# A change to a kernel

A Trainium2 kernel in raw Bass. Each change is traced through the code before it is run; then its result is given, and at the end why.

## The inputs

From the reference program:

~~~python
kernel_name = 'mk_adj_ffn_d1_adj_r2_4bbfc5'
~~~

The reference program's inputs, by name, type and shape:

~~~text
x: float32 [10000, 128]
adj: float32 [10000, 10000]
L0_gnn_item_feat: float32 [10000, 128]
L0_gnn_W_item: float32 [128, 128]
L0_gnn_b_item: float32 [128]
L0_gnn_W_user: float32 [128, 128]
L0_gnn_b_user: float32 [128]
L0_ffn_gate_w: float32 [128, 8]
L0_ffn_gate_b: float32 [8]
L0_ffn_w1: float32 [8, 128, 512]
L0_ffn_b1: float32 [8, 512]
L0_ffn_w2: float32 [8, 512, 128]
L0_ffn_b2: float32 [8, 128]
~~~

## The kernel

This version passes the check below. Parts that the changes do not touch are left out, as marked.

~~~python
from contextlib import ExitStack
import concourse.bass as bass
from concourse import mybir
ALU = mybir.AluOpType
ACT = mybir.ActivationFunctionType
AX = mybir.AxisListType
F32 = mybir.dt.float32
F32R = mybir.dt.float32r
U32 = mybir.dt.uint32
HID = 128
USERS = 10000
ITEMS = 10000
TILES = 4
TP = 125
BLOCK = TILES * TP
BLOCKS = USERS // BLOCK
FULL = ITEMS // 128
REM = ITEMS - FULL * 128
CHUNKS = FULL + 1
SIZES = [4] * 19 + [3]
# ... lines 21 to 29 stand in the diff
assert sum(SIZES) == CHUNKS and GMAX <= 4 and BLOCKS * BLOCK == USERS
EXPERTS = 8
FF = 512
FC = FF // 128
CAP = -(-5 * USERS // (4 * EXPERTS))
SLOT_P = 98
UNIT = 4 * SLOT_P
UNITS_E = -(-CAP // UNIT)
SLOTS_E = UNITS_E * UNIT
SLOTS = EXPERTS * SLOTS_E
UNITS = EXPERTS * UNITS_E
RUN = 14
RUNS = SLOTS_E // RUN
EDGE = EXPERTS * RUN
assert SLOTS_E % RUN == 0 and max(RUNS, EDGE) <= TP
BODY = 2 * UNITS_E
LAG_IN, LAG_MID, LAG_Y, LAG_OUT = 1, 2, 3, 5
REC = 132
# ... lines 48 to 52 left out
W2 = FC * HID + FC + 1
COLS = {}
_at = 0
for _name, _n in (("ident", 128), ("tri", TP), ("rev", TILES * EXPERTS), ("tok", 2 * TILES),
                  ("w_user", HID), ("gate_w", EXPERTS), ("gate_b", TILES * EXPERTS),
                  ("run_at", 1), ("run_no", EXPERTS), ("edge_of", EXPERTS),
                  ("starts", RUNS), ("edge_no", 1), ("edge_at", 1), ("b_user", 1)):
# ... lines 60 to 62 left out
def build(nc, adj_m, adj_r, items_t, x, consts, item_consts, w1, w2, rec_d, out):
    ctx = ExitStack()
    with ctx:
        def sb(name, shape, dt=F32):
            return ctx.enter_context(nc.sbuf_tensor(name, shape, dt))
        def sem(name):
            return ctx.enter_context(nc.semaphore(name))
        cst = sb("cst", [128, NCONST])
        def const(name, rows=128):
            a, b = COLS[name]
# ... lines 73 to 92 stand in the diff
        st = sb("st", [TP, TILES, 6])
        mv = sb("mv", [TP, TILES, 2])
        ve = sb("ve", [TP, TILES])
        xst = sb("xst", [TP, TILES, 6])
        xmv = sb("xmv", [TP, TILES, 2])
        xve = sb("xve", [TP, TILES])
        xrs = sb("xrs", [TP, TILES])
# ... lines 100 to 110 left out
        run = sb("run", [TP, TILES, EXPERTS])
# ... lines 112 to 114 left out
        drop = sb("drop", [TP, TILES])
        slotf = sb("slotf", [TP, TILES])
        slot = sb("slot", [TP, 2, TILES], U32)
        tok = sb("tok", [TP, 2, TILES])
        kept_out = sb("kept_out", [TP, 2, TILES], U32)
        over = sb("over", [TP, TILES])
        cut = sb("cut", [TP, EXPERTS])
# ... lines 122 to 134 stand in the diff
            n = 1
            for s in shape:
                n *= s
            a = tail_at[0]
            tail_at[0] += ring * n
            assert tail_at[0] <= RAW * GMAX * BLOCK
            v = rawf[0:rows, a:a + ring * n]
# ... lines 142 to 152 stand in the diff
        yneg = xb[0:SLOT_P, 1, :, :].rearrange("p j d -> p (j d)").unsqueeze(1)
        ymask = rows[0:SLOT_P, :, :].rearrange("p j d -> p (j d)").unsqueeze(1)
        yout = tail(SLOT_P, 2, 4, HID)
        toki = sb("toki", [SLOT_P, BODY, 4], U32)
        bank = [ctx.enter_context(nc.psum_tensor(f"bank{i}", [128, 512], F32)) for i in range(8)]
        acc = bank[0:2]
        ps_gnn, ps_x, ps_g, ps_h0, ps_h1 = bank[2:7]
# ... lines 160 to 162 left out
        ps_h = [ps_h0, ps_h1]
        ps_mid, ps_in, ps_y, ps_out = bank[0:4], bank[4], bank[5], bank[6]
        consts_loaded = sem("consts_loaded")
# ... lines 166 to 175 left out
        h_product = sem("h_product")
        h_biased = sem("h_biased")
        h_hi_ready = sem("h_hi_ready")
        h_lo_ready = sem("h_lo_ready")
        raw_loaded = [sem(f"raw_loaded{i}") for i in range(RAW)]
        hi_ready = sem("hi_ready")
        lo_ready = sem("lo_ready")
        hi_used = sem("hi_used")
        lo_used = sem("lo_used")
        x_loaded = [sem(f"x_loaded{i}") for i in range(2)]
# ... lines 186 to 194 left out
        x1_ready = sem("x1_ready")
# ... lines 196 to 204 left out
        run_ready = sem("run_ready")
        count_done = sem("count_done")
        slots_ready = sem("slots_ready")
        dve_chain = sem("dve_chain")
# ... lines 209 to 229 left out
        class Chain:
            def __init__(self, eng, s, per):
                self.eng, self.s, self.per, self.n, self.base = eng, s, per, 0, 0
            def round(self, r):
                assert self.n in (0, self.per), (self.n, self.per)
                self.n, self.base = 0, r * self.per
# ... lines 236 to 241 left out
        def blocks(eng, body):
            for i in range(PEEL // 2):
                for q in range(2):
                    body(i, q)
            with eng.Fori(PEEL // 2, BLOCKS // 2 - 1) as i:
                for q in range(2):
                    body(i, q)
            for q in range(2):
                body(BLOCKS // 2 - 1, q)
        def steps(eng, step):
            for k in range(BODY):
                step(0, k, k)
            with eng.Fori(1, UNITS // BODY) as i:
                for k in range(BODY):
                    step(i, k, None)
            for s in range(UNITS, UNITS + LAG_OUT):
                step(s // BODY, s % BODY, s)
        def has(at, lag):
# ... lines 260 to 265 stand in the diff
        def wait_on_dve(dve, s, n):
            dve.wait_ge(s, n)
            nc.vector.memset(carrier_dve[:, :], 0.0)
        def wait_on_pool(pool, s, n, cell=0):
            pool.wait_ge(s, n)
            return nc.gpsimd.tensor_tensor(carrier_pool[:, cell:cell + 1], ones[:, 0:1], ones[:, 0:1], ALU.add)
# ... lines 272 to 296 stand in the diff
                    adj_b = adj_m[b] if fixed else adj_m[bass.ds(b, 1), :, :].rearrange("o p n -> (o p) n")
                    sp.dma_start(raw[:, g % RAW, 0:n], adj_b[:, a:a + n],
                                 max_dma_last_dim=16384).then_inc(raw_loaded[g % RAW], 16)
                    if last:
                        rem_b = adj_r[b] if fixed else adj_r[bass.ds(b, 1), :, :].rearrange("o p n -> (o p) n")
# ... lines 302 to 318 stand in the diff
                    sp.wait_ge(yT_ready, (e - 1) * UNITS_E)
                w1_e = w1[bass.ds(e, 1), :, :].rearrange("o p n -> (o p) n")
                w2_e = w2[bass.ds(e, 1), :, :].rearrange("o p n -> (o p) n")
                sp.dma_start(wb1[:, slot_, :], w1_e).then_inc(weights_loaded[slot_], 16)
                sp.dma_start(wb2[:, slot_, :], w2_e).then_inc(weights_loaded[slot_], 16)
            rec_units = rec_d.rearrange("(r j) c -> r (j c)", j=4)
            def load_rec(q, k, wait):
                if wait:
                    sp.wait_ge(toki_ready, q - BODY + 1)
                    sp.wait_ge(yout_ready, q - BODY + 1)
                sp.dma_start(recq[:, k, :, :].rearrange("p j c -> p (j c)"),
# ... lines 330 to 335 stand in the diff
            for k in range(BODY):
                if k == 2:
                    load_weights(1, 1, False)
                load_rec(k, k, False)
            with sp.Fori(1, UNITS // BODY) as i:
                for k in range(BODY):
                    if k % UNITS_E == 2:
                        load_weights(i * 2 + k // UNITS_E, k // UNITS_E, True)
                    load_rec(i * BODY + k, k, True)
            for q in range(2):
                sp.wait_ge(passed_on[q], BLOCKS // 2 * TILES * 16)
            for k in range(2):
# ... lines 348 to 369 stand in the diff
                    act.wait_ge(gnn_turned, n)
                nc.scalar.activation(gnn[:, 0:BLOCK], acc[q][:, 0:BLOCK], ACT.Identity,
                                     bias=const("b_user")).then_inc(gnn_ready, 1)
            def normalize_x(b, q):
                act.wait_ge(x_norm, b + 1)
                if not isinstance(b, int) or b > 1:
                    act.wait_ge(x2_turned, b - 1)
                for j in range(TILES):
                    last = nc.scalar.activation(rows[:, j, :], xb[:, q, j, :], ACT.Identity,
                                                scale=xrs[:, j:j + 1], bias=xnb[:, j:j + 1])
                last.then_inc(xl_ready, 1)
            def take_xl(b):
                act.wait_ge(xl_turned, b + 1)
                if not isinstance(b, int) or b > 1:
                    act.wait_ge(logits_done, b - 1)
                nc.scalar.copy(colsT[:, :], ps_x[:, 0:BLOCK]).then_inc(xlT_ready, 1)
            def normalize_x1(n, q):
                act.wait_ge(norm_ready, n + 1)
                if not isinstance(n, int) or n < BLOCKS - 1:
                    act.wait_ge(xl_turned, n + 2)
                for j in range(TILES):
                    last = nc.scalar.activation(rows[:, j, :], rec[:, q, j, 0:HID], ACT.Identity,
                                                scale=rec[:, q, j, C_RSTD:C_RSTD + 1],
                                                bias=rec[:, q, j, C_NB:C_NB + 1])
                last.then_inc(x2_ready, 1)
            def take_x2(n):
                act.wait_ge(x2_turned, n + 1)
                if not isinstance(n, int) or n < BLOCKS - 1:
                    act.wait_ge(users_done, n + 2)
                nc.scalar.copy(colsT[:, :], ps_x[:, 0:BLOCK]).then_inc(x2T_ready, 1)
# ... lines 400 to 402 left out
            def body(i, q):
                b = i * 2 + q
                fixed = isinstance(b, int)
                for g in range(GROUPS):
                    high(b, g)
                    if fixed and b == 0 and g + 1 < GROUPS:
                        h_high(g + 1)
                    if g == 4 and (not fixed or b > 0):
                        take_gnn(b - 1, 1 - q)
                    if g == 6:
# ... lines 413 to 424 stand in the diff
            exps(BLOCKS - 2)
            normalize_x1(BLOCKS - 1, 1)
            take_x2(BLOCKS - 1)
            exps(BLOCKS - 1)
            def bias_of(k, lag, col):
                return wb2[:, (k - lag) // UNITS_E % 2, FC * HID + col:FC * HID + col + 1]
            def step(i, k, at):
                s = i * BODY + k
                if has(at, 0) and k % UNITS_E == 0:
# ... lines 434 to 437 left out
                    nc.scalar.copy(w1_hi[:, k // UNITS_E, :], wb1[:, k // UNITS_E, :]).then_inc(w1_hi_ready, 1)
                if has(at, LAG_IN):
# ... lines 440 to 442 left out
                    nc.scalar.copy(x2q_hi[:, (k - LAG_IN) % 2, :], ps_in[:, 0:UNIT]).then_inc(x2q_hi_ready, 1)
# ... lines 444 to 452 left out
                if has(at, LAG_MID):
                    if at is None or at - LAG_MID >= 2:
                        act.wait_ge(y_done, s - 3)
                    for f in range(FC):
                        act.wait_ge(mid_done, (s - 2) * FC + f + 1)
                        nc.scalar.activation(hm[:, (k - LAG_MID) % 2, f, :], ps_mid[f][:, 0:UNIT], ACT.Relu,
                                             bias=bias_of(k, LAG_MID, f)).then_inc(hm_ready, 1)
                if has(at, LAG_Y):
# ... lines 461 to 463 left out
                    nc.scalar.activation(yT[(k - LAG_Y) % 2], ps_y[:, 0:UNIT], ACT.Identity,
# ... lines 465 to 467 left out
        def _(dve):
            v = nc.vector
            chain = Chain(dve, dve_chain, 21)
            x_chain = Chain(dve, x_chain_done, 2)
            x1_chain = Chain(dve, x1_chain_done, 2)
            unused_chain = Chain(dve, dve_unused_chain, 9)
            rev = const("rev", TP).rearrange("p (j e) -> p j e", j=TILES)
            gate_b = const("gate_b", TP).rearrange("p (j e) -> p j e", j=TILES)
            def each(t):
# ... lines 477 to 509 stand in the diff
                own_chain.did(last)
                wait_on_dve(dve, own_chain.s, own_chain.base + own_chain.n)
                for j in range(TILES):
                    last = v.bn_aggr(means[:, j, :], stats[:, j, :])
                own_chain.link(last)
                v.tensor_scalar(out_var[:, :].unsqueeze(2), means[:, :, 1:2], EPS, None,
                                ALU.add).then_inc(done, 1)
            def x_variance(i, q):
                b = i * 2 + q
                x_chain.round(b)
                dve.wait_ge(x_loaded[q], (i + 1) * 32)
                variance(xb[:, q, :, :], xst, xmv, xve, x_chain, x_var)
            def x_offset(b):
                dve.wait_ge(x_rstd, b + 1)
                if not isinstance(b, int) or b > 0:
                    dve.wait_ge(xl_ready, b)
                v.scalar_tensor_tensor(out=xnb[:, :].unsqueeze(2), in0=xmv[:, :, 0:1], scalar=-1.0,
# ... lines 527 to 533 stand in the diff
                    dve.wait_ge(passed_on[q], pairs * (TILES * 16))
# ... lines 535 to 540 stand in the diff
                dve.wait_ge(rstd_ready, n + 1)
                v.scalar_tensor_tensor(out=rec[:, q, :, C_NB:C_NB + 1], in0=mv[:, :, 0:1], scalar=-1.0,
                                       in1=rec[:, q, :, C_RSTD:C_RSTD + 1], op0=ALU.mult,
                                       op1=ALU.mult).then_inc(norm_ready, 1)
            def choose(n):
                chain.round(n)
                dve.wait_ge(logits_done, n + 1)
                chain.link(v.tensor_tensor(lg[:, :, :], ps_logit, gate_b, ALU.add))
# ... lines 549 to 554 stand in the diff
                chain.link(v.tensor_reduce(best[:, :], wmask[:, :, :], AX.X, ALU.max))
                chain.link(v.tensor_tensor(oh[:, :, :], rev, each(best), ALU.is_equal))
                chain.did(v.tensor_copy(run[:, 0, :], oh[:, 0, :]))
                chain.link(v.tensor_tensor(run[:, 1, :], oh[:, 0, :], oh[:, 1, :], ALU.add))
                chain.link(v.tensor_tensor(run[:, 2, :], run[:, 1, :], oh[:, 2, :], ALU.add))
                v.tensor_tensor(run[:, 3, :], run[:, 2, :], oh[:, 3, :], ALU.add).then_inc(run_ready, 1)
            def find_unused():
                dve.wait_ge(total_done, 1)
                unused_chain.round(0)
                unused_chain.link(v.tensor_scalar(cut[:, :], ps_total, float(CAP), None, ALU.min))
                unused_chain.did(v.tensor_scalar(used[:, :], cut[0:RUNS, :], const("run_at", RUNS), BEYOND,
                                                 ALU.is_gt, ALU.mult))
                unused_chain.link(v.tensor_tensor(cut_of[:, :], cut[0:EDGE, :], const("edge_of", EDGE), ALU.mult))
                unused_chain.link(v.tensor_reduce(edge[:, :], cut_of[:, :], AX.X, ALU.add))
# ... lines 569 to 574 stand in the diff
                                                 ALU.mult, ALU.add))
                unused_chain.link(v.tensor_scalar(edge_slot[:, :], runs_begun[:, :], float(RUN),
                                                  const("edge_at", EDGE), ALU.mult, ALU.add))
                unused_chain.link(v.tensor_tensor(taken[:, :], edge[:, :], edge_no[:, :], ALU.is_gt))
                v.scalar_tensor_tensor(out=clear_edge[:, :], in0=taken[:, :], scalar=BEYOND,
                                       in1=edge_slot[:, :], op0=ALU.mult, op1=ALU.add).then_inc(clear_edge_ready, 1)
            def assign(n, q):
                dve.wait_ge(count_done, n + 1)
                dve.wait_ge(run_ready, n + 1)
                chain.link(v.tensor_tensor(place[:, :, :], run[:, :, :],
# ... lines 585 to 590 stand in the diff
                chain.did(v.tensor_tensor(counts[:, :], counts[:, :], run[:, 3, :], ALU.add))
                dve.wait_ge(exp_done, n + 1)
                chain.did(v.tensor_reduce(exs[:, :], ex[:, :, :], AX.X, ALU.add))
                chain.link(v.tensor_copy(rec[:, q, :, C_TOK:C_TOK + 1], tok[:, 0, :].unsqueeze(2)))
                chain.did(v.scalar_tensor_tensor(out=drop[:, :], in0=pos1[:, :], scalar=0.5, in1=over[:, :],
                                                 op0=ALU.is_lt, op1=ALU.max))
                chain.did(v.tensor_tensor(slotf[:, :], base[:, :], pos1[:, :], ALU.add))
                chain.link(v.reciprocal(rec[:, q, :, C_GATE:C_GATE + 1], exs[:, :].unsqueeze(2)))
# ... lines 599 to 602 left out
            def body(i, q):
                b = i * 2 + q
                fixed = isinstance(b, int)
                for g in range(GROUPS):
                    low(b, g)
                    if fixed and b == 0 and g + 1 < GROUPS:
                        h_low(g + 1)
                    if fixed and b == 0 and g + 2 < GROUPS:
                        h_bias(g + 2)
                    if g == 1:
# ... lines 613 to 631 stand in the diff
            dve.wait_ge(consts_loaded, 32)
            v.tensor_copy(tok[:, :, :].rearrange("p a j -> p (a j)"), const("tok", TP)).then_inc(set_up, 1)
            dve.wait_ge(set_up, 4)
            h_bias(0)
            h_low(0)
            h_bias(1)
# ... lines 638 to 648 stand in the diff
                    e = k // UNITS_E
                    dve.wait_ge(w1_hi_ready, i * 2 + e + 1)
                    v.tensor_tensor(w1_lo[:, e, :], wb1[:, e, :], w1_hi[:, e, :].bitcast(F32),
                                    ALU.subtract).then_inc(w1_lo_ready, 1)
                if has(at, LAG_IN):
                    u = (k - LAG_IN) % 2
                    dve.wait_ge(x2q_hi_ready, s)
                    v.tensor_tensor(x2q_lo[:, u, :], ps_in[:, 0:UNIT], x2q_hi[:, u, :].bitcast(F32),
                                    ALU.subtract).then_inc(x2q_lo_ready, 1)
# ... lines 658 to 683 left out
        def _(pool):
            p = nc.gpsimd
            def x_scale(b):
                pool.wait_ge(x_var, b + 1)
                if not isinstance(b, int) or b > 0:
                    pool.wait_ge(xl_ready, b)
                p.tensor_tensor(xrs[:, :], xve[:, :], neghalf[:, :], ALU.pow).then_inc(x_rstd, 1)
            def x1_scale(n, q):
                pool.wait_ge(var_ready, n + 1)
                p.tensor_tensor(rec[:, q, :, C_RSTD:C_RSTD + 1], ve[:, :].unsqueeze(2),
                                neghalf[:, :].unsqueeze(2), ALU.pow).then_inc(rstd_ready, 1)
            def scatter(m, q):
                wait_on_pool(pool, slots_ready, m + 1, q)
                for j in range(TILES):
                    p.indirect_dma_start(rec_d, bass.IndirectOffsetOnAxis(ap=slot[:, q, j:j + 1], axis=0),
                                         rec[:, q, j, :], None, bounds_check=SLOTS - 1,
                                         oob_is_err=False).then_inc(scattered[q], 16)
                for j in range(TILES):
                    p.indirect_dma_start(out, bass.IndirectOffsetOnAxis(ap=kept_out[:, q, j:j + 1], axis=0),
# ... lines 703 to 709 stand in the diff
                pool.wait_ge(clear_edge_ready, 1)
                p.indirect_dma_start(rec_d, bass.IndirectOffsetOnAxis(ap=clear_edge[:, :], axis=0),
                                     zeros[0:EDGE, 0:REC], None, bounds_check=SLOTS - 1,
                                     oob_is_err=False).then_inc(edges_cleared, 16)
            def clear_slots():
                pool.wait_ge(clear_runs_ready, 1)
                for e in range(EXPERTS):
                    p.indirect_dma_start(rec_d.rearrange("(n r) c -> n (r c)", r=RUN),
                                         bass.IndirectOffsetOnAxis(ap=clear_runs[:, e:e + 1], axis=0),
                                         zeros[0:RUNS, :], None, bounds_check=SLOTS // RUN - 1,
                                         oob_is_err=False).then_inc(runs_cleared, 16)
            def body(i, q):
                b = i * 2 + q
                fixed = isinstance(b, int)
                if not fixed or b > 1:
                    scatter(b - 2, q)
# ... lines 726 to 748 stand in the diff
            scatter(BLOCKS - 2, 0)
            scatter(BLOCKS - 1, 1)
            def step(i, k, at):
                n = i * BODY + (k - LAG_OUT)
                if has(at, LAG_OUT):
                    pool.wait_ge(toki_ready, n + 1)
# ... lines 755 to 760 left out
                if has(at, LAG_OUT):
                    for j in range(4):
                        p.indirect_dma_start(out, bass.IndirectOffsetOnAxis(
# ... lines 764 to 768 left out
        def _(pe):
            def h_chunks(g):
# ... lines 771 to 773 left out
                for c in range(SIZES[g]):
                    m = REM if FIRST[g] + c == FULL else 128
                    last = nc.tensor.matmul(ps_h[g % 2][0:m, c * HID:(c + 1) * HID],
                                            items[:, g % 2, c * 128:c * 128 + m], w_item,
                                            start=True, stop=True)
                last.then_inc(h_product, 1)
            def high_part(b, q, g):
                fixed = isinstance(b, int)
                if fixed and b == 0:
                    pe.wait_ge(h_hi_ready, g + 1)
                    pe.wait_ge(h_lo_ready, g + 1)
                elif g == 0 and (not fixed or b > 1):
                    pe.wait_ge(gnn_ready, b - 1)
                pe.wait_ge(hi_ready, b * GROUPS + g + 1)
                for c in range(SIZES[g]):
                    m = REM if FIRST[g] + c == FULL else 128
                    k = FIRST[g] + c
                    a = a_hi[0:m, g % HI_RING, c * BLOCK:(c + 1) * BLOCK]
                    nc.tensor.matmul(acc[q][:, 0:BLOCK], h_hi[0:m, k * HID:(k + 1) * HID], a,
                                     start=(k == 0), stop=False)
                    last = nc.tensor.matmul(acc[q][:, 0:BLOCK], h_lo[0:m, k * HID:(k + 1) * HID], a,
                                            start=False, stop=False)
                last.then_inc(hi_used, 1)
            def low_part(b, q, g):
                pe.wait_ge(lo_ready, b * GROUPS + g + 1)
                for c in range(SIZES[g]):
# ... lines 800 to 806 stand in the diff
                pe.wait_ge(xl_ready, b + 1)
                if not isinstance(b, int) or b > 1:
                    pe.wait_ge(x2T_ready, b - 1)
                for j in range(TILES):
                    last = nc.tensor.transpose(ps_x[:, j * TP:(j + 1) * TP], rows[:, j, :], ident[0:TP, 0:TP])
                last.then_inc(xl_turned, 1)
            def users(b, q):
                pe.wait_ge(xlT_ready, b + 1)
                nc.tensor.matmul(acc[q][:, 0:BLOCK], const("w_user"), colsT[:, :], start=False,
                                 stop=False).then_inc(users_done, 1)
            def turn_gnn(n):
                pe.wait_ge(gnn_ready, n + 1)
                if not isinstance(n, int) or n > 0:
                    pe.wait_ge(x1_ready, n)
# ... lines 821 to 824 left out
            def turn_x2(n):
                pe.wait_ge(x2_ready, n + 1)
                if not isinstance(n, int) or n < BLOCKS - 1:
# ... lines 828 to 833 left out
                for j in range(TILES):
                    last = nc.tensor.matmul(ps_logit[:, j, :], colsT[:, j * TP:(j + 1) * TP], const("gate_w"),
                                            start=True, stop=True)
                last.then_inc(logits_done, 1)
            def count(m):
                pe.wait_ge(run_ready, m + 1)
# ... lines 840 to 845 stand in the diff
                b = i * 2 + q
                fixed = isinstance(b, int)
                for g in range(GROUPS):
                    if fixed and b == 0 and g + 2 < GROUPS:
                        h_chunks(g + 2)
                    high_part(b, q, g)
                    if g > 0:
                        low_part(b, q, g - 1)
                    elif not fixed or b > 0:
                        low_part(b - 1, 1 - q, GROUPS - 1)
                    if g == 4 and (not fixed or b > 1):
# ... lines 857 to 871 stand in the diff
            h_chunks(0)
            h_chunks(1)
            blocks(pe, body)
            low_part(BLOCKS - 1, 1, GROUPS - 1)
            count(BLOCKS - 2)
            turn_gnn(BLOCKS - 1)
# ... lines 878 to 880 left out
            def step(i, k, at):
# ... lines 882 to 898 left out
                if has(at, LAG_MID):
# ... lines 900 to 902 left out
                    for f in range(FC):
# ... lines 904 to 906 left out
                        mid = ps_mid[f][:, 0:UNIT]
                        nc.tensor.matmul(mid, w1_hi[:, w, cols], x2q_hi[:, u, :], start=True, stop=False)
                        nc.tensor.matmul(mid, w1_lo[:, w, cols], x2q_hi[:, u, :], start=False, stop=False)
                        nc.tensor.matmul(mid, w1_hi[:, w, cols], x2q_lo[:, u, :], start=False,
                                         stop=True).then_inc(mid_done, 1)
                if has(at, LAG_Y):
# ... lines 913 to 917 left out
                    for f in range(FC):
                        last = nc.tensor.matmul(ps_y[:, 0:UNIT], wb2[:, w, f * HID:(f + 1) * HID],
# ... lines 920 to 922 left out
def kernel(x, adj, L0_gnn_item_feat, L0_gnn_W_item, L0_gnn_b_item, L0_gnn_W_user, L0_gnn_b_user,
# ... lines 924 to 930 left out
    ).reshape(BLOCKS, 128, FULL * BLOCK)
    adj_r = np.ascontiguousarray(adj_t[:, FULL * 128:]).reshape(BLOCKS, REM, BLOCK)
    consts = np.zeros((128, NCONST), np.float32)
    def put(name, a):
        lo, hi = COLS[name]
        consts[:a.shape[0], lo:hi] = a
# ... lines 937 to 940 left out
    tok = q[:, None] * TILES + np.arange(TILES)[None, :] - BLOCK
# ... lines 942 to 946 left out
    put("run_at", (np.arange(RUNS) * RUN).astype(np.float32)[:, None])
    put("run_no", (e[None, :] * (SLOTS_E // RUN) + np.arange(RUNS)[:, None]).astype(np.float32))
    r = np.arange(EDGE)
    put("edge_of", (r[:, None] // RUN == e[None, :]).astype(np.float32))
    put("starts", np.tile((np.arange(RUNS) * RUN).astype(np.float32), (EDGE, 1)))
    put("edge_no", (r % RUN - RUN).astype(np.float32)[:, None])
    put("edge_at", (r // RUN * SLOTS_E + r % RUN - RUN).astype(np.float32)[:, None])
# ... lines 954 to 969 left out
    aps = [nc.dram_tensor(name, a.shape, mybir.dt.from_np(a.dtype), kind="ExternalInput").ap()
           for name, a in arrays.items()]
    rec_d = nc.dram_tensor("records", (SLOTS, REC), F32, kind="Internal").ap()
# ... lines 973 to 976 left out
~~~

## The check

Each version is built for the chip and then run in the instruction-level simulator with its race detector on. The run must end, and the outputs must be finite and agree with the reference within bounds. A version can fail by a data race, a semaphore race, a deadlock, NaN or inf, wrong values, a read of memory that it has not written, or a refusal by the build. The simulator fills memory that was never written with NaN and refuses most reads of bytes that still belong to an earlier tile.

## Change 1, to the kernel above

~~~diff
--- before.py
+++ after.py
@@ -21,9 +21,8 @@
 GROUPS = len(SIZES)
 FIRST = [sum(SIZES[:g]) for g in range(GROUPS)]
 GMAX = max(SIZES)
-RAW = 5
+RAW = 10
 HI_RING = 4
-LO_RING = 4
 PER_RAW = GROUPS // RAW
 PEEL = 4
 COUNTED = BLOCKS - 3
@@ -73,20 +72,22 @@
             return cst[0:rows, a:b]
         ident = const("ident")
         h_hi = sb("h_hi", [128, CHUNKS * HID], F32R)
+        h_at = nc.sbuf_base
         h_lo = sb("h_lo", [128, CHUNKS * HID], F32R)
+        h_raw = nc.alloc_sbuf_tensor_at("h_raw", [128, CHUNKS * HID], F32, offset=h_at)
+        raw_at = nc.sbuf_base
         raw = sb("raw", [128, RAW, GMAX * BLOCK])
+        a_lo = nc.alloc_sbuf_tensor_at("a_lo", [128, RAW, GMAX * BLOCK], F32R, offset=raw_at)
         a_hi = sb("a_hi", [128, HI_RING, GMAX * BLOCK], F32R)
-        a_lo = sb("a_lo", [128, LO_RING, GMAX * BLOCK], F32R)
-        early = sb("early", [128, max(3 * GMAX * HID, 2 * FF + 2 * W2)])
-        items = early[:, 0:2 * GMAX * HID].rearrange("p (r n) -> p r n", r=2)
-        zeros = early[:, 0:RUN * REC]
-        h_raw = early[:, 2 * GMAX * HID:3 * GMAX * HID]
+        zeros = h_raw[:, 0:RUN * REC]
         xb = sb("xb", [TP, 2, TILES, HID])
         rows = sb("rows", [TP, TILES, HID])
         colsT = sb("colsT", [128, BLOCK])
         gnn = sb("gnn", [128, BLOCK])
         w_item, b_item = gnn[:, 0:HID], gnn[:, HID:2 * HID]
-        rec = sb("rec", [TP, 2, TILES, REC])
+        late = sb("late", [128, 2 * TILES * REC])
+        rec = late[0:TP, :].rearrange("p (q j c) -> p q j c", q=2, j=TILES)
+        items = late[:, 0:2 * GMAX * HID].rearrange("p (r n) -> p r n", r=2)
         ones = sb("ones", [TP, TP])
         counts = sb("counts", [TP, EXPERTS])
         neghalf = sb("neghalf", [TP, TILES])
@@ -122,13 +123,11 @@
         used = sb("used", [RUNS, EXPERTS])
         clear_runs = sb("clear_runs", [RUNS, EXPERTS], U32)
         cut_of = sb("cut_of", [EDGE, EXPERTS])
-        begun = early[0:EDGE, RUN * REC:RUN * REC + RUNS]
+        begun = h_raw[0:EDGE, RUN * REC:RUN * REC + RUNS]
         edge, runs_begun, edge_no, edge_slot, taken = (sb(name, [EDGE, 1]) for name in
                                                        ("edge", "runs_begun", "edge_no", "edge_slot", "taken"))
         clear_edge = sb("clear_edge", [EDGE, 1], U32)
         base = sb("base", [TP, TILES])
-        wb1 = early[:, 0:2 * FF].rearrange("p (r n) -> p r n", r=2)
-        wb2 = early[:, 2 * FF:2 * FF + 2 * W2].rearrange("p (r n) -> p r n", r=2)
         tail_at = [0]
         rawf = raw[:, :, :].rearrange("p r n -> p (r n)")
         def tail(rows, ring, *shape):
@@ -142,11 +141,13 @@
             if len(shape) == 1:
                 return v.rearrange("p (r a) -> p r a", r=ring)
             return v.rearrange("p (r a b) -> p r a b", r=ring, a=shape[0])
+        wb1 = tail(128, 2, FF)
+        wb2 = tail(128, 2, W2)
         hm = tail(128, 2, FC, UNIT)
         recq = tail(SLOT_P, BODY, 4, REC)
         x2q = tail(SLOT_P, 2, 4, HID)
-        x2q_hi, x2q_lo = (t[:, 0, 0:2 * UNIT].rearrange("p (r n) -> p r n", r=2) for t in (a_hi, a_lo))
-        w1_hi, w1_lo = (t[:, 1, 0:2 * FF].rearrange("p (r n) -> p r n", r=2) for t in (a_hi, a_lo))
+        x2q_hi, x2q_lo = (a_hi[:, k, 0:2 * UNIT].rearrange("p (r n) -> p r n", r=2) for k in (0, 1))
+        w1_hi, w1_lo = (a_hi[:, k, 0:2 * FF].rearrange("p (r n) -> p r n", r=2) for k in (2, 3))
         yT = [t[:, 0:UNIT] for t in (gnn, colsT)]
         y = tail(SLOT_P, 1, 4, HID)
         ypos = xb[0:SLOT_P, 0, :, :].rearrange("p j d -> p (j d)").unsqueeze(1)
@@ -260,6 +261,8 @@
             return at is None or 0 <= at - lag < UNITS
         def group_cols(g):
             return SIZES[g] * BLOCK
+        def full_cols(g):
+            return (SIZES[g] - (g == GROUPS - 1)) * BLOCK
         def loads(b, g):
             extra = 1 if g % RAW == (GROUPS - 1) % RAW else 0
             return (b * (PER_RAW + extra) + g // RAW + 1 + (1 if g == GROUPS - 1 else 0)) * 16
@@ -272,25 +275,18 @@
         block = ctx.enter_context(nc.Block())
         @block.sync
         def _(sp):
-            x_rows = x.rearrange("(r j) d -> r (j d)", j=TILES)
-            parts = ((0, 112), (112, TP))
             def load_items(g):
                 if g >= 2:
                     sp.wait_ge(h_product, g - 1)
                 a = FIRST[g] * 128
                 b = min(a + SIZES[g] * 128, ITEMS)
                 sp.dma_start(items[:, g % 2, 0:b - a], items_t[:, a:b]).then_inc(items_loaded[g % 2], 16)
-            def load_x(i, q):
-                b = i * 2 + q
-                for lo, hi in parts:
-                    sp.dma_start(xb[lo:hi, q, :, :].rearrange("p j d -> p (j d)"),
-                                 x_rows[bass.ds(b * TP + lo, hi - lo), :]).then_inc(x_loaded[q], 16)
             def body(i, q):
                 b = i * 2 + q
                 fixed = isinstance(b, int)
                 for g in range(GROUPS):
                     if not fixed or b > 0 or g >= RAW:
-                        sp.wait_ge(lo_ready, b * GROUPS + g - RAW + 1)
+                        sp.wait_ge(lo_used, b * GROUPS + g - RAW + 1)
                     last = g == GROUPS - 1
                     n = (SIZES[g] - last) * BLOCK
                     a = FIRST[g] * BLOCK
@@ -302,17 +298,10 @@
                         sp.dma_start(raw[0:REM, g % RAW, n:n + BLOCK], rem_b).then_inc(raw_loaded[g % RAW], 16)
                     if fixed and b == 0 and g + 2 < GROUPS:
                         load_items(g + 2)
-                    if fixed and b == 0 and g == 6:
-                        load_x(0, 1)
-                    if not fixed or 0 < b < BLOCKS - 1:
-                        if g == 14:
-                            sp.wait_ge(x1_ready, b)
-                            load_x(i + q, 1 - q)
             sp.dma_start(cst[:, :], consts).then_inc(consts_loaded, 16)
             sp.dma_start(gnn[:, 0:2 * HID], item_consts).then_inc(consts_loaded, 16)
             load_items(0)
             load_items(1)
-            load_x(0, 0)
             blocks(sp, body)
             def load_weights(e, slot_, wait):
                 if wait:
@@ -330,6 +319,7 @@
                              rec_units[bass.ds(q * SLOT_P, SLOT_P), :]).then_inc(recq_loaded[k], 16)
             sp.wait_ge(edges_cleared, 16)
             sp.wait_ge(runs_cleared, EXPERTS * 16)
+            sp.wait_ge(lo_used, BLOCKS * GROUPS)
             load_weights(0, 0, False)
             for q in range(2):
                 sp.wait_ge(scattered[q], BLOCKS // 2 * TILES * 16)
@@ -348,22 +338,31 @@
                 sp.wait_ge(sent[k], UNITS // 2 * 64)
         @block.scalar
         def _(act):
-            act.wait_ge(consts_loaded, 32)
+            x_rows = x.rearrange("(r j) d -> r (j d)", j=TILES)
+            parts = ((0, 112), (112, TP))
+            def load_x(i, q):
+                b = i * 2 + q
+                for lo, hi in parts:
+                    act.dma_start(xb[lo:hi, q, :, :].rearrange("p j d -> p (j d)"),
+                                  x_rows[bass.ds(b * TP + lo, hi - lo), :]).then_inc(x_loaded[q], 16)
             def h_high(g):
                 act.wait_ge(h_biased, g + 1)
                 a, n = FIRST[g] * HID, SIZES[g] * HID
                 m = n - HID if g == GROUPS - 1 else n
-                last = nc.scalar.copy(h_hi[:, a:a + m], h_raw[:, 0:m])
+                last = nc.scalar.copy(h_hi[:, a:a + m], h_raw[:, a:a + m])
                 if m < n:
-                    last = nc.scalar.copy(h_hi[0:REM, a + m:a + n], h_raw[0:REM, m:n])
+                    last = nc.scalar.copy(h_hi[0:REM, a + m:a + n], h_raw[0:REM, a + m:a + n])
                 last.then_inc(h_hi_ready, 1)
             def high(b, g):
                 act.wait_ge(raw_loaded[g % RAW], loads(b, g))
                 if not isinstance(b, int) or b > 0 or g >= HI_RING:
                     act.wait_ge(hi_used, b * GROUPS + g - HI_RING + 1)
                     act.wait_ge(lo_ready, b * GROUPS + g - HI_RING + 1)
-                m = group_cols(g)
-                nc.scalar.copy(a_hi[:, g % HI_RING, 0:m], raw[:, g % RAW, 0:m]).then_inc(hi_ready, 1)
+                m, n = full_cols(g), group_cols(g)
+                last = nc.scalar.copy(a_hi[:, g % HI_RING, 0:m], raw[:, g % RAW, 0:m])
+                if m < n:
+                    last = nc.scalar.copy(a_hi[0:REM, g % HI_RING, m:n], raw[0:REM, g % RAW, m:n])
+                last.then_inc(hi_ready, 1)
             def take_gnn(n, q):
                 act.wait_ge(lo_used, (n + 1) * GROUPS)
                 if not isinstance(n, int) or n > 0:
@@ -413,12 +412,19 @@
                         normalize_x(b, q)
                     if g == 7 and (not fixed or b > 1):
                         exps(b - 2)
-                    if g == 12:
+                    if g == 11:
                         take_xl(b)
-                    if g == 13 and (not fixed or b > 0):
+                    if fixed and b == 0 and g == 12:
+                        load_x(0, 1)
+                    if g == 13 and (not fixed or 0 < b < BLOCKS - 1):
+                        act.wait_ge(x1_ready, b)
+                        load_x(i + q, 1 - q)
+                    if g == 15 and (not fixed or b > 0):
                         normalize_x1(b - 1, 1 - q)
-                    if g == 18 and (not fixed or b > 0):
+                    if g == 19 and (not fixed or b > 0):
                         take_x2(b - 1)
+            load_x(0, 0)
+            act.wait_ge(consts_loaded, 32)
             h_high(0)
             blocks(act, body)
             take_gnn(BLOCKS - 1, 1)
@@ -477,33 +483,33 @@
                 return t[:, :].unsqueeze(2).broadcast_to([TP, TILES, EXPERTS])
             def h_bias(g):
                 dve.wait_ge(h_product, g + 1)
-                if g >= 1:
-                    dve.wait_ge(h_lo_ready, g)
-                n = SIZES[g]
+                n, a = SIZES[g], FIRST[g] * HID
                 m = n - 1 if g == GROUPS - 1 else n
-                last = v.tensor_tensor(h_raw[:, 0:m * HID].rearrange("p (c d) -> p c d", d=HID),
+                last = v.tensor_tensor(h_raw[:, a:a + m * HID].rearrange("p (c d) -> p c d", d=HID),
                                        ps_h[g % 2][:, 0:m * HID].rearrange("p (c d) -> p c d", d=HID),
                                        b_item.unsqueeze(1).broadcast_to([128, m, HID]), ALU.add)
                 if m < n:
-                    last = v.tensor_tensor(h_raw[0:REM, m * HID:n * HID], ps_h[g % 2][0:REM, m * HID:n * HID],
+                    last = v.tensor_tensor(h_raw[0:REM, a + m * HID:a + n * HID], ps_h[g % 2][0:REM, m * HID:n * HID],
                                            b_item[0:REM, :], ALU.add)
                 last.then_inc(h_biased, 1)
             def h_low(g):
                 dve.wait_ge(h_hi_ready, g + 1)
                 a, n = FIRST[g] * HID, SIZES[g] * HID
                 m = n - HID if g == GROUPS - 1 else n
-                last = v.tensor_tensor(h_lo[:, a:a + m], h_raw[:, 0:m], h_hi[:, a:a + m].bitcast(F32), ALU.subtract)
+                last = v.tensor_tensor(h_lo[:, a:a + m], h_raw[:, a:a + m], h_hi[:, a:a + m].bitcast(F32), ALU.subtract)
                 if m < n:
-                    last = v.tensor_tensor(h_lo[0:REM, a + m:a + n], h_raw[0:REM, m:n],
+                    last = v.tensor_tensor(h_lo[0:REM, a + m:a + n], h_raw[0:REM, a + m:a + n],
                                            h_hi[0:REM, a + m:a + n].bitcast(F32), ALU.subtract)
                 last.then_inc(h_lo_ready, 1)
             def low(b, g):
                 dve.wait_ge(hi_ready, b * GROUPS + g + 1)
-                if not isinstance(b, int) or b > 0 or g >= LO_RING:
-                    dve.wait_ge(lo_used, b * GROUPS + g - LO_RING + 1)
-                m = group_cols(g)
-                v.tensor_tensor(a_lo[:, g % LO_RING, 0:m], raw[:, g % RAW, 0:m],
-                                a_hi[:, g % HI_RING, 0:m].bitcast(F32), ALU.subtract).then_inc(lo_ready, 1)
+                m, n = full_cols(g), group_cols(g)
+                last = v.tensor_tensor(a_lo[:, g % RAW, 0:m], raw[:, g % RAW, 0:m],
+                                       a_hi[:, g % HI_RING, 0:m].bitcast(F32), ALU.subtract)
+                if m < n:
+                    last = v.tensor_tensor(a_lo[0:REM, g % RAW, m:n], raw[0:REM, g % RAW, m:n],
+                                           a_hi[0:REM, g % HI_RING, m:n].bitcast(F32), ALU.subtract)
+                last.then_inc(lo_ready, 1)
             def variance(rows_of, stats, means, out_var, own_chain, done):
                 for j in range(TILES):
                     last = v.bn_stats(stats[:, j, :], rows_of[:, j, 0:HID])
@@ -527,7 +533,6 @@
                                        in1=xrs[:, :].unsqueeze(2), op0=ALU.mult,
                                        op1=ALU.mult).then_inc(x_norm, 1)
             def add_x(n, q, pairs):
-                x1_chain.round(n)
                 dve.wait_ge(gnn_turned, n + 1)
                 if not isinstance(n, int) or n > 1:
                     dve.wait_ge(scattered[q], pairs * (TILES * 16))
@@ -535,6 +540,8 @@
                 v.scalar_tensor_tensor(out=rec[:, q, :, 0:HID],
                                        in0=ps_gnn[0:TP, :].rearrange("p (j d) -> p j d", j=TILES), scalar=0.0,
                                        in1=xb[:, q, :, :], op0=ALU.max, op1=ALU.add).then_inc(x1_ready, 1)
+            def x1_variance(n, q):
+                x1_chain.round(n)
                 dve.wait_ge(x1_ready, n + 1)
                 variance(rec[:, q, :, :], st, mv, ve, x1_chain, var_ready)
             def x1_offset(n, q):
@@ -549,6 +556,7 @@
                 chain.did(v.tensor_scalar(tok[:, :, :], tok[:, :, :], float(BLOCK), None, ALU.add))
                 chain.link(v.tensor_reduce(mx[:, :], lg[:, :, :], AX.X, ALU.max))
                 v.tensor_tensor(lgm[:, :, :], lg[:, :, :], each(mx), ALU.subtract).then_inc(shifted, 1)
+            def pick(n):
                 dve.wait_ge(shifted, n + 1)
                 chain.link(v.scalar_tensor_tensor(out=wmask[:, :, :], in0=lgm[:, :, :], scalar=0.0, in1=rev,
                                                   op0=ALU.is_ge, op1=ALU.mult))
@@ -569,6 +577,7 @@
                 v.tensor_tensor(clear_runs[:, :], used[:, :], const("run_no", RUNS),
                                 ALU.add).then_inc(clear_runs_ready, 1)
             def find_edges():
+                dve.wait_ge(hi_used, (BLOCKS - 1) * GROUPS + 4)
                 unused_chain.link(v.tensor_scalar(begun[:, :], const("starts", EDGE), edge[:, :], None, ALU.is_lt))
                 unused_chain.link(v.tensor_reduce(runs_begun[:, :], begun[:, :], AX.X, ALU.add))
                 unused_chain.did(v.tensor_scalar(edge_no[:, :], runs_begun[:, :], float(RUN), const("edge_no", EDGE),
@@ -585,6 +594,7 @@
                                            ps_count.unsqueeze(1).broadcast_to([TP, TILES, EXPERTS]), ALU.add))
                 chain.link(v.tensor_tensor(placed[:, :, :], place[:, :, :], oh[:, :, :], ALU.mult))
                 chain.link(v.tensor_reduce(pos1[:, :], placed[:, :, :], AX.X, ALU.add))
+            def settle(n, q):
                 chain.did(v.tensor_scalar(over[:, :], pos1[:, :], float(CAP), None, ALU.is_gt))
                 chain.did(v.tensor_scalar(base[:, :], best[:, :], -float(SLOTS_E), float(SLOTS - 1),
                                           ALU.mult, ALU.add))
@@ -613,19 +623,27 @@
                         x_offset(b)
                     if g == 2 and (not fixed or b > 1):
                         choose(b - 2)
+                    if g == 3 and (not fixed or b > 1):
+                        pick(b - 2)
                     if g == 7 and (not fixed or b > 1):
                         assign(b - 2, q)
-                    if g == 8 and (not fixed or b > 0):
+                    if g == 8 and (not fixed or b > 1):
+                        settle(b - 2, q)
+                    if g == 10 and (not fixed or b > 0):
                         add_x(b - 1, 1 - q, i + q - 1)
-                    if g == 9 and fixed and b == BLOCKS - 1:
+                    if g == 11 and (not fixed or b > 0):
+                        x1_variance(b - 1, 1 - q)
+                    if g == 12 and fixed and b == BLOCKS - 1:
                         find_unused()
-                    if g == 10 and (not fixed or b > 0):
+                    if g == 13 and (not fixed or b > 0):
                         x1_offset(b - 1, 1 - q)
-                    if g == 11 and fixed and b == BLOCKS - 1:
+                    if g == 14 and fixed and b == BLOCKS - 1:
                         find_edges()
-                    if g == 19 and (not fixed or b < BLOCKS - 1):
+                    if g == 17 and (not fixed or b < BLOCKS - 1):
                         x_variance(i + q, 1 - q)
-            v.memset(rec[:, :, :, :], 0.0)
+                    if g == 19 and fixed and b == 0:
+                        dve.wait_ge(h_product, GROUPS)
+                        v.memset(rec[:, :, :, :], 0.0)
             v.memset(ones[:, :], 1.0).then_inc(set_up, 1)
             v.memset(counts[:, :], 0.0).then_inc(set_up, 1)
             v.memset(neghalf[:, :], -0.5).then_inc(set_up, 1)
@@ -638,11 +656,16 @@
             x_variance(0, 0)
             blocks(dve, body)
             choose(BLOCKS - 2)
+            pick(BLOCKS - 2)
             add_x(BLOCKS - 1, 1, BLOCKS // 2 - 1)
+            x1_variance(BLOCKS - 1, 1)
             assign(BLOCKS - 2, 0)
+            settle(BLOCKS - 2, 0)
             x1_offset(BLOCKS - 1, 1)
             choose(BLOCKS - 1)
+            pick(BLOCKS - 1)
             assign(BLOCKS - 1, 1)
+            settle(BLOCKS - 1, 1)
             def step(i, k, at):
                 s = i * BODY + k
                 if has(at, 0) and k % UNITS_E == 0:
@@ -703,7 +726,7 @@
                                          rec[:, q, j, 0:HID], None, bounds_check=USERS - 1,
                                          oob_is_err=False).then_inc(passed_on[q], 16)
             def set_zeros():
-                pool.wait_ge(h_lo_ready, GROUPS)
+                pool.wait_ge(hi_used, (BLOCKS - 1) * GROUPS + 4)
                 p.memset(zeros[0:TP, :], 0.0).then_inc(zeros_set, 1)
                 pool.wait_ge(zeros_set, 1)
             def clear_edges():
@@ -726,23 +749,14 @@
                 if not fixed or b > 0:
                     x1_scale(b - 1, 1 - q)
                 if fixed and b == BLOCKS - 1:
+                    set_zeros()
                     clear_edges()
                     clear_slots()
                 if not fixed or b < BLOCKS - 1:
                     x_scale(b + 1)
             pool.wait_ge(set_up, 4)
             x_scale(0)
-            body(0, 0)
-            set_zeros()
-            body(0, 1)
-            for i in range(1, PEEL // 2):
-                for q in range(2):
-                    body(i, q)
-            with pool.Fori(PEEL // 2, BLOCKS // 2 - 1) as i:
-                for q in range(2):
-                    body(i, q)
-            for q in range(2):
-                body(BLOCKS // 2 - 1, q)
+            blocks(pool, body)
             x1_scale(BLOCKS - 1, 1)
             pool.wait_ge(edges_cleared, 16)
             pool.wait_ge(runs_cleared, EXPERTS * 16)
@@ -800,7 +814,7 @@
                     m = REM if FIRST[g] + c == FULL else 128
                     k = FIRST[g] + c
                     last = nc.tensor.matmul(acc[q][:, 0:BLOCK], h_hi[0:m, k * HID:(k + 1) * HID],
-                                            a_lo[0:m, g % LO_RING, c * BLOCK:(c + 1) * BLOCK],
+                                            a_lo[0:m, g % RAW, c * BLOCK:(c + 1) * BLOCK],
                                             start=False, stop=(k == CHUNKS - 1))
                 last.then_inc(lo_used, 1)
             def turn_x(b):
@@ -840,6 +854,7 @@
                 nc.tensor.matmul(ps_count, const("tri", TP), run[:, 3, :], start=True, stop=False)
                 nc.tensor.matmul(ps_count, ones[:, :], counts[:, :], start=False, stop=True).then_inc(count_done, 1)
             def total(m):
+                pe.wait_ge(run_ready, m + 1)
                 nc.tensor.matmul(ps_total, ones[:, :], run[:, 3, :], start=True, stop=False)
                 nc.tensor.matmul(ps_total, ones[:, :], counts[:, :], start=False, stop=True).then_inc(total_done, 1)
             def body(i, q):
@@ -857,15 +872,15 @@
                         if fixed and b == BLOCKS - 1:
                             total(b - 2)
                         count(b - 2)
-                    if g == 5 and (not fixed or b > 0):
+                    if g == 6 and (not fixed or b > 0):
                         turn_gnn(b - 1)
                     if g == 8:
                         turn_x(b)
                     if g == 14:
                         users(b, q)
-                    if g == 15 and (not fixed or b > 0):
+                    if g == 17 and (not fixed or b > 0):
                         turn_x2(b - 1)
-                    if g == 18 and (not fixed or b > 0):
+                    if g == 19 and (not fixed or b > 0):
                         logits(b - 1)
             pe.wait_ge(consts_loaded, 32)
             pe.wait_ge(set_up, 4)
~~~

### Trace

1. The hunks in order:
   - Constants: RAW 5 to 10, LO_RING removed, PER_RAW becomes 2.
   - Buffers: h_raw placed over h_lo, a_lo over raw; zeros and begun move into h_raw; `early` removed; items shares `late` with rec.
   - Second phase: wb1 and wb2 enter the tail of raw; x2q and w1 halves all sit in a_hi slots 0 to 3.
   - New full_cols.
   - SP: waits lo_used in place of lo_ready, loses load_x, gains a wait lo_used 400.
   - ACT: gains load_x; h_high uses full columns; high splits the last chunk; stages move to g 11, 12, 13, 15, 19.
   - DVE: h_bias and low lose a wait each; add_x, choose and assign are split; find_edges waits hi_used; stages move; the rec memset moves to block 0, g 19.
   - Pool: set_zeros moves to the last block.
   - PE: a_lo index, a wait in total, stages at 6, 17, 19.

2. Placement. `h_at = nc.sbuf_base` is read just before h_lo. h_hi takes 79*128*4 = 40448 bytes, a multiple of 512, so any start rounding applied to h_hi leaves h_lo starting at the same base. h_lo is the same size and so keeps raw_at exact too. raw and a_lo are both 128 x 80000 bytes per partition.

3. Space. Old raw + a_hi + a_lo was 40000 + 32000 + 32000 = 104000. New is 80000 + 32000 = 112000, so +8000. `early` was max(1536, 1024 + 2*517) = 2058 words, 8232 bytes, now gone. late is 1056 words = 4224 bytes, the same as rec. The net is 232 bytes less than a version that fits.

4. Tail assertion: wb1 1024, wb2 1034, hm 3136, recq 8*4*132 = 4224, x2q 1024, y 512, yout 1024, in all 11978 words against 10*2000 = 20000. It holds.

5. Load counts with RAW 10. Slot 9 gets groups 9 and 19, and group 19 has two DMAs. loads(b,9) = (3b+1)*16 and loads(b,19) = (3b+3)*16; slot 0 gives (2b+1)*16 and (2b+2)*16. Each matches the issued DMAs, and a later load in the slot is held back by lo_used, so no partial sum of two loads can meet the threshold early.

6. Can a raw slot be overwritten too soon, since it now also holds a_lo? At b=0, g=10 SP waits lo_used 1, at b=1, g=0 it waits 11, at b=19, g=19 it waits 390. Each is exactly the low_part of ten groups earlier. That matmul follows DVE `low`, which follows hi_ready, so the ACT read of raw is also over. The removed DVE wait on lo_used is replaced by lo_used, DMA, raw_loaded, hi_ready.

7. `low` writes a_lo at the same addresses as its in0 raw, element for element, both 4 bytes; an fp32 tensor_tensor runs in 1x mode according to the Trainium skill's VectorE perf-mode page, so there is no split-half order to upset. The same holds for h_low over h_raw.

8. Unwritten rows: group 19's third chunk is loaded only in rows 0:16. high and low now take 1000 columns on 128 rows and 500 on 16 rows; the matmul takes 0:m with m = 16. h_bias, h_high and h_low split likewise. No undefined row is read.

9. h_bias lost the wait on h_lo_ready. h_raw was one group's buffer; now group g uses columns FIRST[g]*128 onward, disjoint from the group being read. PSUM reuse rests on omitted h_chunks waits that the diff leaves alone.

10. items against rec. The last items reader is h_chunks(19), on PE at body g=17. The rec memset waits h_product 20. First rec writes come from add_x(0) in block 1, g 10, whose gnn_turned wait follows PE low_part(1, g), hence lo_ready increments after the memset. Pool's x1_scale(0) follows var_ready. Scatter finds every rec column set.

11. zeros and begun over h_lo. SLOTS_E = 4*392 = 1568, RUNS = 112, so zeros is columns 0:1848 and begun 1848:1960. hi_used 19*20+4 means groups 0 to 3 of the last block are done, chunks 0 to 15, columns 0:2048. Only high_part reads h_lo. Both Pool and DVE wait for that value, and the wait precedes each write.

12. load_x on ACT. Block b=1 at g=13 waits x1_ready 1, then loads block 2 into xb[0]. Readers of xb[0]: variance and add_x on DVE precede x1_ready; ACT's normalize_x(0) is followed through xl_ready, PE, xl_turned, take_xl. Block 18 loads block 19; block 0 loads 1 at g=12. x_variance at g=17 waits (i+1)*32, both parts. Each block is loaded once.

13. Does ACT at g=13 hang? x1_ready b needs DVE g=10, gnn_turned b from PE g=6, gnn_ready from ACT g=4, lo_used 20b from PE g=0. All lie behind ACT's position; high(10) is issued already. normalize_x1 at 15 needs x1_offset at DVE 13, which needs Pool x1_scale after x1_variance at 11. PE 17 needs ACT 15; take_x2 at ACT 19 needs PE 17, users at 14; logits at PE 19 needs ACT 19. No edge leads forward.

14. Last block on Pool: scatter(17) needs settle at 8, x1_scale(18) needs 11, set_zeros needs hi_used 384, clear_edges needs find_edges at 14, behind x1_offset at 13, which needs the x1_scale already issued. No cycle.

15. total formerly sat behind DVE g=2 by lo_ready of group 3. pick now comes after low(3), so that order is lost; the added `pe.wait_ge(run_ready, m + 1)` supplies it. Its later reader find_unused at 12 waits total_done, and logits at PE 19 follows norm_ready from DVE 13, so that logits write does not meet that read should they share a bank.

16. Chain splits: pos1 ends assign with a link, and settle then reads it; exp_done is waited inside settle at 8 while ACT exps is at 7. The calls keep their order and count, so the per-round totals stay. In the tail, choose, pick, assign, settle for 18 precede round 19.

17. Second phase. ACT's take_gnn(19) waits lo_used 400 before w1_hi goes to slot 2; w1_lo in slot 3 follows w1_hi_ready. Last users of slots 2 and 3 are groups 18 and 19, over by lo_used 400. x2q halves take 784 words in slots 0 and 1. wb1 and wb2 overlay raw slots 0 and 1, and SP waits lo_used 400 first. recq follows on the same queue.

18. Weighing: the riskiest new access is zeros and begun written over h_lo while the last block still multiplies; hi_used 384 frees 2048 columns against 1960 used. The in-place a_lo is closed by SP's lo_used wait. What remains open is in omitted waits and the placement call. The forecast is a pass.

Verdict before the run: it passes the check (chance of passing: 86 in 100).

### Result

The version passed the check.

## Why change 1 passed

A near version failed with a data race:

~~~text
RaceCondition: Single-core race (core 0)
READ(run) without proper synchronization with prior op WRITE(run) which is DVE instruction #1305, but this READ is only synchronized with DVE instructions through #1298.
Prior Instruction I-3383 : DVE TensorTensor wait:S[dve_chain]>=366 out=[dt.float32@run_set+24:[[32, 125], [1, 8]]] in=[dt.float32@run_set+16:[[32, 125], [1, 8]], dt.float32@oh_set+24:[[32, 125], [1, 8]]] op=AluOpType.add  update:S[run_ready]++1
[cut]
~~~

From that version to this one:

~~~diff
--- before.py
+++ after.py
@@ -855,4 +855,5 @@
                 nc.tensor.matmul(ps_count, ones[:, :], counts[:, :], start=False, stop=True).then_inc(count_done, 1)
             def total(m):
+                pe.wait_ge(run_ready, m + 1)
                 nc.tensor.matmul(ps_total, ones[:, :], run[:, 3, :], start=True, stop=False)
                 nc.tensor.matmul(ps_total, ones[:, :], counts[:, :], start=False, stop=True).then_inc(total_done, 1)
~~~

The place easiest to break is PE's read of `run[:, 3, :]` in `total`. In the kernel before, the tail of `choose`, run at DVE g 2, wrote `run` before `low(b, 3)`. PE at g 4 runs `low_part(b, 3)` before `total`, so its `lo_ready` wait covered the write.

The change moves that tail into `pick`, called at g 3 after `low(b, 3)`. The `lo_ready` wait now ends just before `pick`. `total(b - 2)` is called before `count(b - 2)`, so the `run_ready` wait inside `count` comes too late. The added `pe.wait_ge(run_ready, m + 1)` in `total` restores the order.

The near version differs only by that line. Its message names the missing order: a READ of `run` against DVE #1305, the TensorTensor that updates `run_ready`, with synchronization only through #1298. The gap is seven, and `pick` issues seven DVE instructions, which fits #1298 being `low(b, 3)`. The reading instruction is cut from the message; it is likely the first matmul of `total`.

The deciding rule is in the code and the message: PE may read `run` only after a wait that covers its last DVE write. The Trainium skill agrees that engines run in parallel and synchronize only through semaphores.

The trace in hindsight. The forecast was right. Step 15 decided it: it saw that `pick` comes after `low(3)`, that the order through `lo_ready` is lost, and that the added wait supplies it. Step 18 instead called the writes of zeros and begun over h_lo the riskiest; those are closed by `hi_used` 384, which frees 2048 columns against 1960 used.

Step 9 rested on the left-out waits of `h_chunks`, and step 18 left the placement call open. The pass settles for the checker that the PSUM reuse and the overlaid tensors are accepted; no chip run is shown.

To carry over. When a producer's tail is moved to a later stage, find every reader on another engine that was ordered only by an unrelated semaphore counted between the old and new places, and check that each has its own wait before its first read.
